# Re-timed software pipeline for the attention and routing phase, with four-deep probability buffers and router ranks evacuated by the Scalar engine

A Trainium2 kernel in raw Bass, reviewed for correctness before it was run.

## The reference

~~~python
import numpy as np
import jax
import jax.numpy as jnp
def _softmax(x, axis=-1):
    return jax.nn.softmax(x, axis=axis)
def _gelu(x):
    return jax.nn.gelu(x, approximate=True)
def _silu(x):
    return jax.nn.silu(x)
def _sigmoid(x):
    return jax.nn.sigmoid(x)
def _layernorm(x, axis=-1, eps=1e-05):
    m = jnp.mean(x, axis=axis, keepdims=True)
    v = jnp.var(x, axis=axis, keepdims=True)
    return (x - m) / jnp.sqrt(v + eps)
def _scatter_add(tgt, idx, src, axis=0):
    return tgt.at[idx].add(src)
def _segment_sum(src, seg, n):
    return jax.ops.segment_sum(src, seg, n)
kernel_name = 'mk_xattn_ffn_d1_seqx_r8_b61e9e'
def setup_inputs(seed: int=0):
    np.random.seed(seed)
    _w = jnp.asarray
    def _rec_inputs():
        import jax
        import jax.numpy as jnp
        _rk = jax.random.key(seed)
        x = -0.0002928 + 1 * jax.random.normal(jax.random.fold_in(_rk, 1), (64, 128, 128), jnp.float32)
        _lenS = 128 - jax.random.randint(jax.random.fold_in(_rk, 7), (64,), 0, max(1, 128 // 4) + 1, jnp.int32)
        _lenS2 = 120 - jax.random.randint(jax.random.fold_in(_rk, 8), (64,), 0, max(1, 120 // 4) + 1, jnp.int32)
        _ctx_1024P = jax.random.normal(jax.random.fold_in(_rk, 11), (64, 16, 128), jnp.float32)
        _ctx_1024c = jax.random.dirichlet(jax.random.fold_in(_rk, 511), 0.3 * jnp.ones((16,), jnp.float32), (64, 120))
        _ctx_1024t = jnp.einsum('bsk,bkd->bsd', _ctx_1024c, _ctx_1024P)
        _ctx_1024t = _ctx_1024t * jax.lax.rsqrt(jnp.mean(jnp.square(_ctx_1024t)) + 1e-12) * 0.953939
        ctx_1024 = -1.39393e-06 + 0.999914 * (_ctx_1024t + 0.3 * jax.random.normal(jax.random.fold_in(_rk, 611), (64, 120, 128), jnp.float32))
        return (x, ctx_1024)
    x, ctx_1024 = _rec_inputs()
    def _L0_xattn_setup():
        import jax, jax.numpy as jnp
        import numpy as np
        D_MODEL = 128
        HEAD = 16
        D_K = D_MODEL // HEAD
        key = jax.random.key(seed)
        ks = jax.random.split(key, 11)
        B, S = (2, 256)
        scale = 1.0 / np.sqrt(D_MODEL)
        inp = {'q': jax.random.normal(ks[0], (B, S, D_MODEL), dtype=jnp.float32), 'k': jax.random.normal(ks[1], (B, S, D_MODEL), dtype=jnp.float32), 'v': jax.random.normal(ks[2], (B, S, D_MODEL), dtype=jnp.float32), 'wq': jax.random.normal(ks[3], (D_MODEL, D_MODEL), dtype=jnp.float32) * scale, 'bq': jnp.zeros((D_MODEL,), dtype=jnp.float32), 'wk': jax.random.normal(ks[4], (D_MODEL, D_MODEL), dtype=jnp.float32) * scale, 'bk': jnp.zeros((D_MODEL,), dtype=jnp.float32), 'wv': jax.random.normal(ks[5], (D_MODEL, D_MODEL), dtype=jnp.float32) * scale, 'bv': jnp.zeros((D_MODEL,), dtype=jnp.float32), 'wo': jax.random.normal(ks[6], (D_MODEL, D_MODEL), dtype=jnp.float32) * scale, 'bo': jnp.zeros((D_MODEL,), dtype=jnp.float32)}
        return inp
    _L0_xattn_all = _L0_xattn_setup()
    _L0_xattn_in = {k: v for k, v in _L0_xattn_all.items() if k in ('wq', 'bq', 'wk', 'bk', 'wv', 'bv', 'wo', 'bo')}
    del _L0_xattn_all
    def _L0_ffn_setup():
        import jax, jax.numpy as jnp
        import numpy as np
        TOP_K = 2
        NUM_EXPERTS = 8
        DIM = 128
        HIDDEN = 352
        BS, SLEN = (2, 128)
        def _grouped_ffn(x, w1, w2, w3, counts):
            num_experts = w1.shape[0]
            ends = jnp.cumsum(counts)
            starts = ends - counts
            t = jnp.arange(x.shape[0])
            out = jnp.zeros((x.shape[0], w2.shape[-1]), x.dtype)
            for e in range(num_experts):
                m = ((t >= starts[e]) & (t < ends[e])).astype(x.dtype)[:, None]
                xe = x * m
                h = jax.nn.silu(xe @ w1[e]) * (xe @ w3[e])
                out = out + h @ w2[e] * m
            return out
        key = jax.random.key(seed)
        k = jax.random.split(key, 5)
        std = 0.02
        return {'x': jax.random.normal(k[0], (BS, SLEN, DIM), jnp.float32), 'gate_w': jax.random.normal(k[1], (NUM_EXPERTS, DIM), jnp.float32) * std, 'expert_bias': jnp.zeros((NUM_EXPERTS,), jnp.float32), 'w1': jax.random.normal(k[2], (NUM_EXPERTS, DIM, HIDDEN), jnp.float32) * std, 'w2': jax.random.normal(k[3], (NUM_EXPERTS, HIDDEN, DIM), jnp.float32) * std, 'w3': jax.random.normal(k[4], (NUM_EXPERTS, DIM, HIDDEN), jnp.float32) * std}
    _L0_ffn_all = _L0_ffn_setup()
    _L0_ffn_in = {k: v for k, v in _L0_ffn_all.items() if k in ('gate_w', 'expert_bias', 'w1', 'w2', 'w3')}
    del _L0_ffn_all
    return {'x': x, 'ctx_1024': ctx_1024, 'L0_xattn_wq': _L0_xattn_in['wq'], 'L0_xattn_bq': _L0_xattn_in['bq'], 'L0_xattn_wk': _L0_xattn_in['wk'], 'L0_xattn_bk': _L0_xattn_in['bk'], 'L0_xattn_wv': _L0_xattn_in['wv'], 'L0_xattn_bv': _L0_xattn_in['bv'], 'L0_xattn_wo': _L0_xattn_in['wo'], 'L0_xattn_bo': _L0_xattn_in['bo'], 'L0_ffn_gate_w': _L0_ffn_in['gate_w'], 'L0_ffn_expert_bias': _L0_ffn_in['expert_bias'], 'L0_ffn_w1': _L0_ffn_in['w1'], 'L0_ffn_w2': _L0_ffn_in['w2'], 'L0_ffn_w3': _L0_ffn_in['w3']}
def reference(x, ctx_1024, L0_xattn_wq, L0_xattn_bq, L0_xattn_wk, L0_xattn_bk, L0_xattn_wv, L0_xattn_bv, L0_xattn_wo, L0_xattn_bo, L0_ffn_gate_w, L0_ffn_expert_bias, L0_ffn_w1, L0_ffn_w2, L0_ffn_w3):
    import jax
    import jax.numpy as jnp
    def _L0_xattn_ref(q, k, v, wq, bq, wk, bk, wv, bv, wo, bo):
        import jax, jax.numpy as jnp
        import numpy as np
        D_MODEL = 128
        HEAD = 16
        D_K = D_MODEL // HEAD
        B, S, _ = q.shape
        def proj(x, w, b):
            y = x @ w.T + b
            return y.reshape(B, -1, HEAD, D_K).transpose(0, 2, 1, 3)
        qh, kh, vh = (proj(q, wq, bq), proj(k, wk, bk), proj(v, wv, bv))
        scores = jnp.einsum('bhqd,bhkd->bhqk', qh, kh) / jnp.sqrt(jnp.float32(D_K))
        probs = jax.nn.softmax(scores, axis=-1)
        ctx = jnp.einsum('bhqk,bhkd->bhqd', probs, vh)
        concat = ctx.transpose(0, 2, 1, 3).reshape(B, S, D_MODEL)
        return concat @ wo.T + bo
    def _L0_ffn_ref(x, gate_w, expert_bias, w1, w2, w3):
        import jax, jax.numpy as jnp
        import numpy as np
        TOP_K = 2
        NUM_EXPERTS = 8
        DIM = 128
        HIDDEN = 352
        BS, SLEN = (2, 128)
        def _grouped_ffn(x, w1, w2, w3, counts):
            num_experts = w1.shape[0]
            ends = jnp.cumsum(counts)
            starts = ends - counts
            t = jnp.arange(x.shape[0])
            out = jnp.zeros((x.shape[0], w2.shape[-1]), x.dtype)
            for e in range(num_experts):
                m = ((t >= starts[e]) & (t < ends[e])).astype(x.dtype)[:, None]
                xe = x * m
                h = jax.nn.silu(xe @ w1[e]) * (xe @ w3[e])
                out = out + h @ w2[e] * m
            return out
        bs, slen, dim = x.shape
        num_experts = gate_w.shape[0]
        xf = x.reshape(bs * slen, dim)
        scores = jax.nn.softmax((xf @ gate_w.T).astype(jnp.float32), axis=-1)
        _, sel = jax.lax.top_k(scores + expert_bias, TOP_K)
        top_scores = jnp.take_along_axis(scores, sel, axis=1).reshape(-1)
        sel_flat = sel.reshape(-1)
        counts = jnp.zeros((num_experts,), jnp.int32).at[sel_flat].add(1)
        order = jnp.argsort(sel_flat, stable=True)
        top_scores_sorted = top_scores[order]
        token_idx = order // TOP_K
        routed = xf[token_idx] * top_scores_sorted[:, None].astype(xf.dtype)
        routed_out = _grouped_ffn(routed, w1, w2, w3, counts)
        out = jnp.zeros_like(xf).at[token_idx].add(routed_out)
        return out.reshape(bs, slen, dim)
    x = x + _L0_xattn_ref(_layernorm(x, axis=-1), ctx_1024, ctx_1024, L0_xattn_wq, L0_xattn_bq, L0_xattn_wk, L0_xattn_bk, L0_xattn_wv, L0_xattn_bv, L0_xattn_wo, L0_xattn_bo)
    x = x + _L0_ffn_ref(_layernorm(x, axis=-1), L0_ffn_gate_w, L0_ffn_expert_bias, L0_ffn_w1, L0_ffn_w2, L0_ffn_w3)
    return x
_drawn_inputs = setup_inputs
def setup_inputs(seed=0):
    import zlib
    import numpy as np
    out = dict(_drawn_inputs(seed))
    spreads = {'L0_xattn_bq': (0.0, 0.374),
     'L0_xattn_bk': (0.0, 0.8),
     'L0_xattn_bv': (0.0, 0.1),
     'L0_xattn_bo': (0.0, 0.1),
     'L0_ffn_expert_bias': (0.0, 0.8)}
    factors = {'L0_ffn_gate_w': 8.0, 'L0_ffn_w1': 8.0, 'L0_ffn_w2': 8.0, 'L0_ffn_w3': 8.0}
    for name, (base, spread) in spreads.items():
        noise = np.random.default_rng([zlib.crc32(name.encode()), seed]).standard_normal(out[name].shape)
        drawn = base * np.exp(spread * noise) if base else spread * noise
        out[name] = jnp.asarray(drawn.astype(out[name].dtype))
    for name, factor in factors.items():
        out[name] = (out[name] * factor).astype(out[name].dtype)
    return out
~~~

## The kernel before

This version passed the check below.

Parts that the change does not touch are left out, as marked.

~~~python
from contextlib import ExitStack
import concourse.bass as bass
from concourse import mybir
F32 = mybir.dt.float32
BF16 = mybir.dt.bfloat16
I32 = mybir.dt.int32
U32 = mybir.dt.uint32
ALU = mybir.AluOpType
ACT = mybir.ActivationFunctionType
AX = mybir.AxisListType
P = 128
HEADS = 16
EPS = 1e-5
class Counter:
    def __init__(self, sem, step=1):
        self.sem, self.step = sem, step
    def done(self, ins):
        ins.then_inc(self.sem, self.step)
    def wait(self, eng, runs):
        if isinstance(runs, int) and runs <= 0:
            return
        eng.wait_ge(self.sem, runs * self.step)
class Ring(Counter):
# ... lines 24 to 28 left out
    def reusable(self, eng, item, q):
        if not (isinstance(item, int) and item < self.n):
            eng.wait_ge(self.sem, (item - q) * (16 * self.per // self.n))
def walk(eng, steps, per, unroll, first, last, low, high, total):
    def one(rnd, phase):
        for g in range(per):
# ... lines 35 to 48 left out
def build(nc, x, ctx_in, wqT, bq, wkT, bk, wvT, bv, woT, bo, gateT, ebias, w1, w2, w3, out):
    B, S, D = x.shape
    K = ctx_in.shape[1]
    DH = D // HEADS
    E, _, HID = w1.shape
    T = B * S
    SCALE = float(DH) ** -0.5
    GROUPS = 4
    HC = (HID + P - 1) // P
    CHUNK = [min(P, HID - c * P) for c in range(HC)]
    CAP = T + P
    NT = 2 * T // P + E - 1
    SPARE = (E - 1) * P
    ROW = D + 1
    NOWHERE = 4 * T
    assert S == P and D == P and HEADS == 4 * GROUPS and DH == 8
    xs_dram = nc.dram_tensor("expert_rows", [E * CAP + SPARE, ROW], F32, kind="Internal").ap()
    y_dram = nc.dram_tensor("expert_results", [2 * T, D], F32, kind="Internal").ap()
    with ExitStack() as stack:
        def sb(name, shape, dt=F32):
            return stack.enter_context(nc.sbuf_tensor(name, shape, dt))
        def ps(name, shape, dt=F32):
            return stack.enter_context(nc.psum_tensor(name, shape, dt))
        names = iter(range(10 ** 6))
        def counter(name, step=1):
            return Counter(stack.enter_context(nc.semaphore(f"{name}_{next(names)}")), step)
        def ring(name, n, per=1):
            return Ring(stack.enter_context(nc.semaphore(name)), n, per)
# ... lines 77 to 81 left out
        w2_s = sb("w2_s", [P, HC, E * D])
        ident = sb("ident", [P, P])
        head1, headmask = sb("head1", [P, HEADS]), sb("headmask", [P, 4])
        before = sb("before", [P, P], BF16)
# ... lines 86 to 91 left out
        XB = 4
        x_s, c_s = sb("x_s", [P, XB, D]), sb("c_s", [P, XB, D])
        x2 = sb("x2", [P, B, D])
        st1, mv1, ve1 = sb("st1", [P, 6]), sb("mv1", [P, 2, 2]), sb("ve1", [P, 2])
        rs1, sh1 = sb("rs1", [P, 2]), sb("sh1", [P, 2])
        st2, mv2, ve2 = sb("st2", [P, 6]), sb("mv2", [P, 2, 2]), sb("ve2", [P, 2])
        rs2, sh2 = sb("rs2", [P, 2]), sb("sh2", [P, 2])
        xn = sb("xn", [P, 2, D])
        xcT = sb("xcT", [P, D + K])
        qT, kz = sb("qT", [P, 2, P]), sb("kz", [P, 2, 4, K])
        v1 = sb("v1", [P, 4, HEADS, DH + 1])
        nmx = sb("nmx", [P, 2, 4])
        prob = sb("prob", [P, 2, 4, K])
        pT = sb("pT", [P, 2, 4, P])
        uT = sb("uT", [P, GROUPS, P])
        rden, on, onT = sb("rden", [P, HEADS]), sb("on", [P, D]), sb("onT", [P, P])
        x2s = sb("x2s", [P, 2, D])
        xn2, xn2T = sb("xn2", [P, 4, D]), sb("xn2T", [P, P])
        lmax, ex, esum = sb("lmax", [P, 1]), sb("ex", [P, 2, E]), sb("esum", [P, 2])
        rsum, biased = sb("rsum", [P, 2]), sb("biased", [P, E])
        top, topi = sb("top", [P, 8]), sb("topi", [P, 8], U32)
        chosen = sb("chosen", [P, 2, 2, E], BF16)
        gate_w, gates = sb("gate_w", [P, 2, E]), sb("gates", [P, 2, 2])
        row_of = sb("row_of", [P, 2, 2, E])
        place_w, places = sb("place_w", [P, 2, E]), sb("places", [P, 2, 2], I32)
        rows = sb("rows", [P, 2, 2, ROW])
        cnt, cnt_i, cnt_j = sb("cnt", [P, E]), sb("cnt_i", [P, E], I32), sb("cnt_j", [P, E], I32)
        ntile, upto, jump = sb("ntile", [P, E]), sb("upto", [P, E]), sb("jump", [P, E])
        tvec, passed, first_row = sb("tvec", [1, NT]), sb("passed", [1, NT]), sb("first_row", [1, NT])
        jumps = sb("jumps", [1, NT])
        t_exp, t_row = sb("t_exp", [1, NT], I32), sb("t_row", [1, NT], I32)
        pad_f, pad_i = sb("pad_f", [P, E]), sb("pad_i", [P, E], I32)
        padding = sb("padding", [P, ROW])
# ... lines 125 to 130 left out
        LG = 4
        ya, yb, tot = sb("ya", [P, 2, LG, D]), sb("yb", [P, 2, LG, D]), sb("tot", [P, 2, LG, D])
        bank = [ps(f"bank{n}", [P, 512]) for n in range(8)]
        score_b, prT_b, u_b, m_a, m_b, m_c = bank[0:2], bank[2:4], bank[4], bank[5], bank[6], bank[7]
        h1_b, h3_b, hT_b, y_b, xT_b = bank[0:2], bank[2:4], bank[4:6], bank[6], bank[7]
        weights, ffn_weights, consts = counter("weights", 16), counter("ffn_weights", 16), counter("consts")
        mask_r, ready, bo_p, bo_ready = (counter(n) for n in ("mask_r", "ready", "bo_p", "bo_ready"))
        spare_r = counter("spare_r", 16)
        c = {n: counter(n) for n in (
            "stats1 var1 eps1 rstd1 shift1 xn xbo ln1T ln1T_e proj qT kz v S max sub exp PT PT_e PV U OT rden on "
            "onT onT_e O x2 keep stats2 var2 eps2 rstd2 shift2 xn2 xn2T xn2T_e logits lmax ex rsum biased top "
            "topi chosen gate_w gates pos row_of place_w places rows1 rows2 placed").split()}
        loads = [ring(f"loads{n}", XB, 2) for n in range(XB)]
        scat = [ring(f"scat{n}", 2, 2) for n in range(2)]
        table, padded, pad_rows = counter("table"), counter("padded", 16), counter("pad_rows")
        f = {n: counter("f_" + n) for n in "xT xT_e where h act hid hT hT_e y y_e".split()}
        tile_in = [ring(f"tile_in{n}", 4) for n in range(4)]
        tile_out = [ring(f"tile_out{n}", 4) for n in range(4)]
        y_in = [ring(f"y_in{n}", 2, 2) for n in range(2)]
        added, total, stored = counter("added"), counter("total"), [ring(f"stored{n}", 2) for n in range(2)]
        block = stack.enter_context(nc.Block())
        N_WEIGHTS, N_FFN, N_CONSTS = 10, 2 + HC, 18
        def batches(eng, steps):
            walk(eng, steps, GROUPS, 4, -3, B + 5, 9, B - 3, B)
        def tiles(eng, steps):
            walk(eng, steps, 1, 4, -2, NT + 1, 6, 6 + (NT - 8) // 4 * 4, NT)
        BY_HEAD = (1,)
        def sub_runs(b, g):
            return (4 - len(BY_HEAD)) * b + sum(j not in BY_HEAD for j in range(g + 1))
        def scores_out(eng, b, g):
            if (g - 2) % 4 in BY_HEAD:
                c["exp"].wait(eng, 4 * b + g - 1)
            else:
                c["sub"].wait(eng, sub_runs(b - (g < 2), (g - 2) % 4))
        def settled(eng):
            eng.nop(nofuse=True)
        def upto_b(n):
            return min(n, B) if isinstance(n, int) else n
        @block.sync
        def _(eng):
# ... lines 171 to 177 left out
            def load(b, q):
                for step in ("xn", "xbo", "ln1T"):
                    c[step].wait(eng, b - XB + 1)
                loads[q].done(eng.dma_start(x_s[:, q, :], x[bass.ds(b, 1), :, :].rearrange("a s d -> (a s) d")))
                loads[q].done(eng.dma_start(c_s[0:K, q, :],
                                            ctx_in[bass.ds(b, 1), :, :].rearrange("a s d -> (a s) d")))
# ... lines 184 to 230 left out
        def _(eng):
            pad_rows.done(eng.memset(padding[:, 0:D], 0.0))
            pad_rows.done(eng.memset(padding[:, D:ROW].bitcast(I32), NOWHERE))
            made = [0]
            def const(ins):
                consts.done(ins)
                made[0] += 1
# ... lines 238 to 253 left out
            const(eng.iota(region[:, :], [[CAP, E]], base=0, channel_multiplier=0,
                           allow_small_or_imprecise_dtypes=True))
            const(eng.iota(row_of[:, 1, 1, :], [[CAP, E]], base=0, channel_multiplier=0,
                           allow_small_or_imprecise_dtypes=True))
            const(eng.iota(place_of[:, :, :], [[P, B], [T, 2]], base=0, channel_multiplier=1))
            const(eng.iota(iota_p[:, :], [[0, 1]], base=0, channel_multiplier=1,
                           allow_small_or_imprecise_dtypes=True))
            const(eng.iota(tvec[:, :], [[1, NT]], base=0, channel_multiplier=0,
                           allow_small_or_imprecise_dtypes=True))
            const(eng.memset(v1[:, :, :, :], 1.0))
            const(eng.memset(hidT[:, :, :, :], 0.0))
            const(eng.memset(xcT[:, :], 0.0))
            assert made[0] == N_CONSTS
            weights.wait(eng, N_WEIGHTS)
            def rstd(n, mv, ve, rs, sh):
                def run(b, q):
                    h = q % 2
                    c[f"var{n}"].wait(eng, b + 1)
                    c["xn" if n == 1 else "xn2"].wait(eng, b - 1)
                    settled(eng)
                    c[f"eps{n}"].done(eng.tensor_scalar(ve[:, h:h + 1], mv[:, h, 1:2], EPS, None, ALU.add))
                    c[f"eps{n}"].wait(eng, b + 1)
                    c[f"rstd{n}"].done(eng.tensor_tensor(rs[:, h:h + 1], ve[:, h:h + 1], minus_half[:, :],
                                                         ALU.pow))
                    c[f"rstd{n}"].wait(eng, b + 1)
                    settled(eng)
                    c[f"shift{n}"].done(eng.tensor_scalar(sh[:, h:h + 1], mv[:, h, 0:1], rs[:, h:h + 1], -1.0,
                                                          ALU.mult, ALU.mult))
                return run
            def keep_input(b, q):
                loads[q].landed(eng, b, q)
                c["xbo"].done(eng.tensor_tensor(x2[:, bass.ds(b, 1), :].rearrange("p a d -> p (a d)"),
                                                x_s[:, q, :], bo_sum[:, :], ALU.add))
            def keep(b, q):
                c["x2"].wait(eng, b + 1)
                settled(eng)
                c["keep"].done(eng.tensor_copy(x2[:, bass.ds(b, 1), :].rearrange("p a d -> p (a d)"),
                                               x2s[:, q % 2, :]))
            def scatter(b, q):
                h = q % 2
                scat[h].reusable(eng, b, h)
                c["gates"].wait(eng, b + 1)
                c["xn2"].wait(eng, b + 1)
                settled(eng)
                for k in range(2):
                    c[f"rows{k + 1}"].done(eng.tensor_scalar(rows[:, h, k, 0:D], xn2[:, q, :],
                                                             gates[:, h, k:k + 1], rsum[:, h:h + 1],
                                                             ALU.mult, ALU.mult))
                c["placed"].done(eng.tensor_copy(
                    rows[:, h, :, D:ROW].bitcast(I32),
                    place_of[:, bass.ds(b, 1), :].rearrange("p a k -> p k a")))
                c["rows2"].wait(eng, b + 1)
                c["placed"].wait(eng, b + 1)
                c["places"].wait(eng, b + 1)
                settled(eng)
                for k in range(2):
                    scat[h].done(eng.indirect_dma_start(
                        xs_dram, bass.IndirectOffsetOnAxis(ap=places[:, h, k:k + 1], axis=0),
                        rows[:, h, k, :], None))
            bo_ready.wait(eng, 1)
            batches(eng, [(-8, rstd(1, mv1, ve1, rs1, sh1)), (9, keep), (10, rstd(2, mv2, ve2, rs2, sh2)),
                          (-7, keep_input), (23, scatter)])
            table.wait(eng, 1)
            for e in range(E):
                padded.done(eng.indirect_dma_start(
                    xs_dram, bass.IndirectOffsetOnAxis(ap=pad_i[:, e:e + 1], axis=0), padding[:, :], None))
            def keep_places(t, q):
                tile_in[q].landed(eng, t, q)
                tile_out[q].reusable(eng, t, q)
                settled(eng)
                f["where"].done(eng.tensor_copy(where[:, q:q + 1], xs[:, q, D:ROW].bitcast(I32)))
# ... lines 325 to 333 left out
        def _(eng):
# ... lines 335 to 341 left out
            bo_p.wait(eng, 1)
            bo_ready.done(eng.tensor_tensor(bo_sum[:, :], bo_b[:, :], m_c[:, 0:D], ALU.add))
            def stats1(b, q):
                loads[q].landed(eng, b, q)
                c["var1"].wait(eng, b)
                settled(eng)
                c["stats1"].done(eng.bn_stats(st1[:, :], x_s[:, q, :]))
            def var1(b, q):
                c["stats1"].wait(eng, b + 1)
                c["xn"].wait(eng, b - 1)
                settled(eng)
                c["var1"].done(eng.bn_aggr(mv1[:, q % 2, :], st1[:, :]))
            def keys(b, q):
                h = q % 2
                c["proj"].wait(eng, b + 1)
# ... lines 357 to 361 left out
            def maxima(g):
                def run(b, q):
                    n, h = 4 * b + g, g % 2
                    c["S"].wait(eng, n + 1)
                    scores_out(eng, b, g)
                    c["max"].done(eng.tensor_reduce(nmx[:, h, :], score_b[h][:, 0:4 * K].rearrange(
                        "p (j k) -> p j k", j=4), AX.X, ALU.max, negate=True))
                return run
            def shifted(g):
                def run(b, q):
                    n, h = 4 * b + g, g % 2
                    c["max"].wait(eng, n + 1)
                    c["PT"].wait(eng, n - 1)
                    c["sub"].done(eng.tensor_tensor(
                        prob[:, h, :, :], score_b[h][:, 0:4 * K].rearrange("p (j k) -> p j k", j=4),
                        nmx[:, h, :].unsqueeze(2).broadcast_to((P, 4, K)), ALU.add))
                return run
            def denominators(b, q):
                c["OT"].wait(eng, b + 1)
                c["on"].wait(eng, b)
                c["rden"].done(eng.reciprocal(rden[:, :].unsqueeze(2), o_all[:, :, DH:DH + 1]))
            def divide(b, q):
                c["rden"].wait(eng, b + 1)
                c["onT"].wait(eng, b)
                c["on"].done(eng.tensor_tensor(on[:, :].rearrange("p (n d) -> p n d", d=DH), o_all[:, :, 0:DH],
                                               rden[:, :].unsqueeze(2).broadcast_to((P, HEADS, DH)), ALU.mult))
            def residual(b, q):
                c["O"].wait(eng, b + 1)
                c["xbo"].wait(eng, b + 1)
                c["keep"].wait(eng, b - 1)
                c["xn2"].wait(eng, b - 1)
                c["x2"].done(eng.tensor_tensor(x2s[:, q % 2, :], m_c[:, 0:D],
                                               x2[:, bass.ds(b, 1), :].rearrange("p a d -> p (a d)"), ALU.add))
            def stats2(b, q):
                c["x2"].wait(eng, b + 1)
                c["var2"].wait(eng, b)
                settled(eng)
                c["stats2"].done(eng.bn_stats(st2[:, :], x2s[:, q % 2, :]))
            def var2(b, q):
                c["stats2"].wait(eng, b + 1)
                c["xn2"].wait(eng, b - 1)
                settled(eng)
                c["var2"].done(eng.bn_aggr(mv2[:, q % 2, :], st2[:, :]))
            def logit_max(b, q):
                c["logits"].wait(eng, b + 1)
                c["ex"].wait(eng, b)
                c["lmax"].done(eng.tensor_reduce(lmax[:, :], m_a[:, 0:E], AX.X, ALU.max, negate=True))
            def share(b, q):
                h = q % 2
                c["ex"].wait(eng, b + 1)
                c["rows2"].wait(eng, b - 1)
                c["rsum"].done(eng.reciprocal(rsum[:, h:h + 1], esum[:, h:h + 1]))
            def bias(b, q):
                h = q % 2
                c["rsum"].wait(eng, b + 1)
                c["topi"].wait(eng, b)
                c["biased"].done(eng.scalar_tensor_tensor(out=biased[:, :], in0=ex[:, h, :],
                                                          scalar=rsum[:, h:h + 1], in1=eb_b[:, :],
                                                          op0=ALU.mult, op1=ALU.add))
            def best(b, q):
                c["biased"].wait(eng, b + 1)
                c["topi"].wait(eng, b)
                settled(eng)
                c["top"].done(eng.max(top[:, :], biased[:, :]))
            def best_index(b, q):
                c["top"].wait(eng, b + 1)
                c["chosen"].wait(eng, b)
                settled(eng)
                c["topi"].done(eng.max_index(topi[:, :], top[:, :], biased[:, :]))
            def one_hot(b, q):
                c["topi"].wait(eng, b + 1)
                c["pos"].wait(eng, b - 1)
                c["place_w"].wait(eng, b - 1)
                c["chosen"].done(eng.tensor_tensor(
                    chosen[:, q % 2, :, :], iota_e[:, :].unsqueeze(1).broadcast_to((P, 2, E)),
                    topi[:, 0:2].unsqueeze(2).broadcast_to((P, 2, E)), ALU.is_equal))
            def gate_parts(b, q):
                h = q % 2
                c["chosen"].wait(eng, b + 1)
                c["gates"].wait(eng, b)
                c["gate_w"].done(eng.tensor_tensor(gate_w[:, :, :], chosen[:, h, :, :],
                                                   ex[:, h, :].unsqueeze(1).broadcast_to((P, 2, E)), ALU.mult))
            def gate_sums(b, q):
                c["gate_w"].wait(eng, b + 1)
                c["rows2"].wait(eng, b - 1)
                c["gates"].done(eng.tensor_reduce(gates[:, q % 2, :], gate_w[:, :, :], AX.X, ALU.add))
            def rank(b, q):
                h = q % 2
                c["pos"].wait(eng, b + 1)
                c["row_of"].wait(eng, b)
                c["place_w"].wait(eng, b - 1)
                c["row_of"].done(eng.tensor_tensor(
                    row_of[:, h, :, :], m_c[:, 0:2 * E].rearrange("p (a e) -> p a e", a=2),
                    row_of[:, 1 - h, 1, :].unsqueeze(1).broadcast_to((P, 2, E)), ALU.add))
            def place_parts(b, q):
                h = q % 2
                c["row_of"].wait(eng, b + 1)
                c["places"].wait(eng, b)
                c["place_w"].done(eng.tensor_tensor(
                    place_w[:, :, :], chosen[:, h, :, :],
                    row_of[:, h, 0, :].unsqueeze(1).broadcast_to((P, 2, E)), ALU.mult))
            def place_sums(b, q):
                h = q % 2
                c["place_w"].wait(eng, b + 1)
                scat[h].reusable(eng, b, h)
                with nc.allow_low_precision(reason="row numbers are whole and below 2**24"):
                    c["places"].done(eng.tensor_reduce(places[:, h, :], place_w[:, :, :], AX.X, ALU.add))
            o_all = m_b[:, :].rearrange("p (n w) -> p n w", w=32)
            batches(eng, [(g, maxima(g)) for g in range(4)] +
                    [(-10, stats1), (7, divide), (9, stats2), (17, bias), (18, best_index), (19, gate_parts),
                     (22, place_parts)] +
                    [(g, shifted(g)) for g in range(4) if g not in BY_HEAD] +
                    [(-9, var1), (-4, keys), (6, denominators), (8, residual), (9, var2), (15, logit_max),
                     (16, share), (17, best), (18, one_hot), (19, gate_sums), (21, rank), (22, place_sums)])
            made = [0]
            def link(ins):
                c["row_of"].done(ins)
                made[0] += 1
                c["row_of"].wait(eng, B + made[0])
            c["row_of"].wait(eng, B)
            c["keep"].wait(eng, B)
            final = row_of[:, (B - 1) % 2, 1, :]
            link(eng.tensor_tensor(cnt[:, :], final, region[:, :], ALU.subtract))
            link(eng.tensor_scalar(cnt_i[:, :], cnt[:, :], float(P - 1), None, ALU.add))
# ... lines 486 to 518 left out
            def add_up(n, q):
# ... lines 520 to 523 left out
                total.done(eng.tensor_tensor(tot[:, q, :, :], tot[:, q, :, :],
                                             x2[:, bass.ds(n * LG, LG), :], ALU.add))
            for n in range(2):
                add_up(n, n)
            with eng.Fori(1, B // LG // 2) as r:
                for q in range(2):
                    add_up(r * 2 + q, q)
        @block.scalar
        def _(eng):
            ready.wait(eng, 2)
            def exps(g):
                def run(b, q):
                    n, h = 4 * b + g, g % 2
                    if g in BY_HEAD:
                        c["max"].wait(eng, n + 1)
                        c["PT"].wait(eng, n - 1)
                        for j in range(4):
                            ins = eng.activation(prob[:, h, j, :], score_b[h][:, j * K:j * K + K], ACT.Exp,
                                                 bias=nmx[:, h, j:j + 1])
                        c["exp"].done(ins)
                    else:
                        c["sub"].wait(eng, sub_runs(b, g))
                        c["exp"].done(eng.activation(prob[:, h, :, :], prob[:, h, :, :], ACT.Exp))
                return run
            def probs(g):
                def run(b, q):
                    n, h = 4 * b + g, g % 2
                    c["PT"].wait(eng, n + 1)
                    c["PV"].wait(eng, n - 1)
                    c["PT_e"].done(eng.activation(pT[0:K, h, :, :],
                                                  prT_b[h][0:K, :].rearrange("k (j t) -> k j t", j=4), ACT.Copy))
                return run
            def inputs(b, q):
                c["ln1T"].wait(eng, b + 1)
                c["proj"].wait(eng, b)
                c["ln1T_e"].done(eng.activation(xcT[:, :], m_a[:, 0:D + K], ACT.Copy))
            def queries(b, q):
                h = q % 2
                c["proj"].wait(eng, b + 1)
                c["S"].wait(eng, 4 * b - 4)
                c["qT"].done(eng.activation(qT[:, h, :], m_a[:, 0:P], ACT.Identity, bias=bqs_s[:, 0:1],
                                            scale=SCALE))
            def values(b, q):
                c["kz"].wait(eng, b + 1)
                c["PV"].wait(eng, 4 * b - 12)
                c["v"].done(eng.activation(v1[0:K, q, :, 0:DH],
                                           m_b[0:K, P:2 * P].rearrange("p (n d) -> p n d", d=DH), ACT.Copy))
            def normalise(n, src, mv_done, dst_ring, dst):
                def run(b, q):
                    h = q % 2
# ... lines 574 to 576 left out
                    else:
                        c["rows2"].wait(eng, b - 3)
                    c[mv_done].done(eng.activation(dst[:, q % dst_ring, :], src(q), ACT.Identity,
                                                   bias=(sh1, sh2)[n - 1][:, h:h + 1],
                                                   scale=(rs1, rs2)[n - 1][:, h:h + 1]))
                return run
            def context(b, q):
                c["PV"].wait(eng, 4 * b + 4)
                c["OT"].wait(eng, b)
                c["U"].done(eng.activation(uT[:, :, :], u_b[:, :].rearrange("p (g t) -> p g t", g=GROUPS),
                                           ACT.Copy))
            def heads(b, q):
                c["onT"].wait(eng, b + 1)
                c["O"].wait(eng, b)
                c["onT_e"].done(eng.activation(onT[:, :], m_c[:, 0:P], ACT.Copy))
            def normed(b, q):
                c["xn2T"].wait(eng, b + 1)
                c["logits"].wait(eng, b)
                c["xn2T_e"].done(eng.activation(xn2T[:, :], m_c[:, 0:P], ACT.Copy))
            def router(b, q):
                h = q % 2
                c["lmax"].wait(eng, b + 1)
                c["gate_w"].wait(eng, b - 1)
                c["ex"].done(eng.activation(ex[:, h, :], m_a[:, 0:E], ACT.Exp, bias=lmax[:, 0:1],
                                            accum_out=esum[:, h:h + 1]))
            batches(eng, [(g, exps(g)) for g in range(4)] + [(g + 1, probs(g)) for g in range(4)] +
                    [(-7, normalise(1, lambda q: x_s[:, q, :], "xn", 2, xn)), (5, context), (7, heads),
                     (11, normalise(2, lambda q: x2s[:, q % 2, :], "xn2", 4, xn2)), (14, normed), (15, router),
                     (-6, inputs), (-4, queries), (-3, values)])
            def tokens(t, q):
                f["xT"].wait(eng, t + 1)
                f["h"].wait(eng, t - 3)
                f["xT_e"].done(eng.activation(xsT[:, q, :], xT_b[:, 0:P], ACT.Copy))
            def silu(t, q):
                h = q % 2
                f["h"].wait(eng, t + 1)
                f["hid"].wait(eng, t - 1)
                f["act"].done(eng.activation(act[:, h, :], h1_b[h][:, 0:HID], ACT.Silu))
            def result(t, q):
                f["y"].wait(eng, t + 1)
                tile_out[q].reusable(eng, t, q)
                f["y_e"].done(eng.activation(y_s[:, q, :], y_b[:, 0:D], ACT.Copy))
            tiles(eng, [(0, silu), (-2, tokens), (2, result)])
            def store(n, q):
# ... lines 621 to 629 left out
        def _(eng):
            ready.wait(eng, 2)
            bo_p.done(eng.matmul(m_c[:, 0:D], bv_s[:, 0:1].broadcast_to((P, P)), wo_s[:, :],
                                 start=True, stop=True))
            bo_ready.wait(eng, 1)
            def inputs(b, q):
                h = q % 2
                c["xn"].wait(eng, b + 1)
                c["qT"].wait(eng, b)
                eng.transpose(m_a[:, 0:D], xn[:, h, :], ident[:, :])
                c["ln1T"].done(eng.transpose(m_a[:, D:D + K], c_s[0:K, q, :], ident[0:K, 0:K]))
            def project(b, q):
                c["ln1T_e"].wait(eng, b + 1)
                c["ex"].wait(eng, b - 4)
                c["on"].wait(eng, b - 2)
                eng.matmul(m_a[:, 0:P], wq_s[:, :], xcT[:, 0:D], start=True, stop=True)
                eng.matmul(m_b[:, 0:K], wk_s[:, :], xcT[:, D:D + K], start=True, stop=True)
                c["proj"].done(eng.matmul(m_b[0:K, P:2 * P], xcT[:, D:D + K], wv_s[:, :], start=True, stop=True))
            def scores(g):
                def run(b, q):
                    n, h = 4 * b + g, g % 2
                    r = slice(32 * g, 32 * g + 32)
                    if g == 0:
                        c["qT"].wait(eng, b + 1)
                        c["kz"].wait(eng, b + 1)
                    scores_out(eng, b, g)
                    c["S"].done(eng.matmul(score_b[h][:, 0:4 * K], qT[r, q % 2, :],
                                           kz[r, q % 2, :, :].rearrange("p j k -> p (j k)"),
                                           start=True, stop=True, tile_position=(32 * g, 0)))
                return run
            def turn(g):
                def run(b, q):
                    n, h = 4 * b + g, g % 2
                    c["exp"].wait(eng, n + 1)
                    c["PT_e"].wait(eng, n - 1)
                    for j in range(4):
                        ins = eng.transpose(prT_b[h][0:K, j * P:j * P + P], prob[:, h, j, :], ident[:, :])
                    c["PT"].done(ins)
                return run
            def mix(g):
                def run(b, q):
                    n, h = 4 * b + g, g % 2
                    c["PT_e"].wait(eng, n + 1)
                    if g == 0:
                        c["v"].wait(eng, b + 1)
                        c["U"].wait(eng, b)
                    for j in range(4):
                        ins = eng.matmul(u_b[32 * j:32 * j + DH + 1, g * P:g * P + P],
                                         v1[0:K, q, 4 * g + j, :], pT[0:K, h, j, :],
                                         start=True, stop=True, tile_position=(0, 32 * j))
                    c["PV"].done(ins)
                return run
            def back(b, q):
                c["U"].wait(eng, b + 1)
                c["kz"].wait(eng, upto_b(b + 3))
                c["v"].wait(eng, upto_b(b + 3))
                for g in range(GROUPS):
                    ins = eng.transpose(m_b[:, g * P:g * P + P], uT[:, g, :], ident[:, :])
                c["OT"].done(ins)
            def heads(b, q):
                c["on"].wait(eng, b + 1)
                c["xn2T_e"].wait(eng, b - 1)
                c["onT"].done(eng.transpose(m_c[:, 0:P], on[:, :], ident[:, :]))
            def out_proj(b, q):
                c["onT_e"].wait(eng, b + 1)
                c["O"].done(eng.matmul(m_c[:, 0:D], onT[:, :], wo_s[:, :], start=True, stop=True))
            def normed(b, q):
                c["xn2"].wait(eng, b + 1)
                c["row_of"].wait(eng, b - 1)
                c["xn2T"].done(eng.transpose(m_c[:, 0:P], xn2[:, q, :], ident[:, :]))
            def router(b, q):
                c["xn2T_e"].wait(eng, b + 1)
                c["ln1T_e"].wait(eng, upto_b(b + 6))
                c["logits"].done(eng.matmul(m_a[:, 0:E], xn2T[:, :], gate_s[:, :], start=True, stop=True))
            def ranks(b, q):
                c["chosen"].wait(eng, b + 1)
                c["x2"].wait(eng, upto_b(b + 4))
                for n, over in enumerate((before, ones)):
                    for k in range(2):
                        ins = eng.matmul(m_c[:, n * E:n * E + E], over[:, :], chosen[:, q % 2, k, :],
                                         start=(k == 0), stop=(k == 1))
                c["pos"].done(ins)
            batches(eng, [(g - 1, scores(g)) for g in range(4)] +
                    [(-4, project), (-6, inputs), (6, back), (7, heads), (8, out_proj), (14, normed),
                     (15, router), (21, ranks)] +
                    [(g + 1, turn(g)) for g in range(4)] + [(g + 2, mix(g)) for g in range(4)])
            table.wait(eng, 1)
            ffn_weights.wait(eng, N_FFN)
            def tokens(t, q):
                tile_in[q].landed(eng, t, q)
                f["xT_e"].wait(eng, t)
                f["xT"].done(eng.transpose(xT_b[:, 0:P], xs[:, q, 0:D], ident[:, :]))
            def up(t, q):
                h = q % 2
# ... lines 724 to 730 left out
            def turn_hidden(t, q):
# ... lines 732 to 734 left out
                for k in range(HC):
                    ins = eng.transpose(hT_b[h][0:CHUNK[k], k * P:k * P + P],
                                        hid[:, h, k * P:k * P + CHUNK[k]], ident[:, :])
                f["hT"].done(ins)
            def down(t, q):
                h = q % 2
# ... lines 741 to 744 left out
                for k in range(HC):
                    ins = eng.matmul(y_b[:, 0:D], hidT[0:CHUNK[k], h, k, :],
                                     w2_s[0:CHUNK[k], k, bass.ds(e * D, D)],
                                     start=(k == 0), stop=(k == HC - 1))
                f["y"].done(ins)
            tiles(eng, [(-2, tokens), (0, up), (1, turn_hidden), (2, down)])
def kernel(**inputs):
# ... lines 752 to 755 left out
    laid = {
        "x": inputs["x"], "ctx_in": inputs["ctx_1024"],
        "wqT": inputs[p + "wq"].T, "bq": inputs[p + "bq"], "wkT": inputs[p + "wk"].T, "bk": inputs[p + "bk"],
        "wvT": inputs[p + "wv"].T, "bv": inputs[p + "bv"], "woT": inputs[p + "wo"].T, "bo": inputs[p + "bo"],
        "gateT": inputs["L0_ffn_gate_w"].T, "ebias": inputs["L0_ffn_expert_bias"],
        "w1": inputs["L0_ffn_w1"], "w2": inputs["L0_ffn_w2"], "w3": inputs["L0_ffn_w3"],
    }
    nc = bacc.Bacc("TRN2", target_bir_lowering=False, num_devices=1)
    arrays, args = {}, {}
    for name, value in laid.items():
        a = np.ascontiguousarray(value)
        arrays[f"in_{name}"] = a
        args[name] = nc.dram_tensor(f"in_{name}", a.shape, mybir.dt.from_np(a.dtype), kind="ExternalInput").ap()
    out = nc.dram_tensor("out_0", laid["x"].shape, F32, kind="ExternalOutput").ap()
# ... lines 770 to 773 left out
~~~

## The change

The change gives the attention and routing pipeline more slack by spreading its steps over more ticks. `prob` and `pT` grow from two to four slots, one per head group, so their reuse waits relax from the previous half to the previous batch. The rank counts move to columns `P:P+2E` of `m_c`, and the Scalar engine copies them into a new SBUF tile `pos`, so the Vector engine no longer reads that bank for ranks. The group handled head by head becomes 3, and the waits on the shared PSUM banks are rewritten for the new order.

~~~diff
--- before.py
+++ after.py
@@ -100,10 +100,10 @@
         xcT = sb("xcT", [P, D + K])
         qT, kz = sb("qT", [P, 2, P]), sb("kz", [P, 2, 4, K])
         v1 = sb("v1", [P, 4, HEADS, DH + 1])
         nmx = sb("nmx", [P, 2, 4])
-        prob = sb("prob", [P, 2, 4, K])
-        pT = sb("pT", [P, 2, 4, P])
+        prob = sb("prob", [P, GROUPS, 4, K])
+        pT = sb("pT", [P, GROUPS, 4, P])
         uT = sb("uT", [P, GROUPS, P])
         rden, on, onT = sb("rden", [P, HEADS]), sb("on", [P, D]), sb("onT", [P, P])
         x2s = sb("x2s", [P, 2, D])
         xn2, xn2T = sb("xn2", [P, 4, D]), sb("xn2T", [P, P])
@@ -111,8 +111,9 @@
         rsum, biased = sb("rsum", [P, 2]), sb("biased", [P, E])
         top, topi = sb("top", [P, 8]), sb("topi", [P, 8], U32)
         chosen = sb("chosen", [P, 2, 2, E], BF16)
         gate_w, gates = sb("gate_w", [P, 2, E]), sb("gates", [P, 2, 2])
+        pos = sb("pos", [P, 2, E])
         row_of = sb("row_of", [P, 2, 2, E])
         place_w, places = sb("place_w", [P, 2, E]), sb("places", [P, 2, 2], I32)
         rows = sb("rows", [P, 2, 2, ROW])
         cnt, cnt_i, cnt_j = sb("cnt", [P, E]), sb("cnt_i", [P, E], I32), sb("cnt_j", [P, E], I32)
@@ -138,9 +139,9 @@
         spare_r = counter("spare_r", 16)
         c = {n: counter(n) for n in (
             "stats1 var1 eps1 rstd1 shift1 xn xbo ln1T ln1T_e proj qT kz v S max sub exp PT PT_e PV U OT rden on "
             "onT onT_e O x2 keep stats2 var2 eps2 rstd2 shift2 xn2 xn2T xn2T_e logits lmax ex rsum biased top "
-            "topi chosen gate_w gates pos row_of place_w places rows1 rows2 placed").split()}
+            "topi chosen gate_w gates pos pos_e row_of place_w places rows1 rows2 placed").split()}
         loads = [ring(f"loads{n}", XB, 2) for n in range(XB)]
         scat = [ring(f"scat{n}", 2, 2) for n in range(2)]
         table, padded, pad_rows = counter("table"), counter("padded", 16), counter("pad_rows")
         f = {n: counter("f_" + n) for n in "xT xT_e where h act hid hT hT_e y y_e".split()}
@@ -150,12 +151,12 @@
         added, total, stored = counter("added"), counter("total"), [ring(f"stored{n}", 2) for n in range(2)]
         block = stack.enter_context(nc.Block())
         N_WEIGHTS, N_FFN, N_CONSTS = 10, 2 + HC, 18
         def batches(eng, steps):
-            walk(eng, steps, GROUPS, 4, -3, B + 5, 9, B - 3, B)
+            walk(eng, steps, GROUPS, 4, -4, B + 5, 8, B - 4, B)
         def tiles(eng, steps):
             walk(eng, steps, 1, 4, -2, NT + 1, 6, 6 + (NT - 8) // 4 * 4, NT)
-        BY_HEAD = (1,)
+        BY_HEAD = (3,)
         def sub_runs(b, g):
             return (4 - len(BY_HEAD)) * b + sum(j not in BY_HEAD for j in range(g + 1))
         def scores_out(eng, b, g):
             if (g - 2) % 4 in BY_HEAD:
@@ -310,10 +311,10 @@
                     scat[h].done(eng.indirect_dma_start(
                         xs_dram, bass.IndirectOffsetOnAxis(ap=places[:, h, k:k + 1], axis=0),
                         rows[:, h, k, :], None))
             bo_ready.wait(eng, 1)
-            batches(eng, [(-8, rstd(1, mv1, ve1, rs1, sh1)), (9, keep), (10, rstd(2, mv2, ve2, rs2, sh2)),
-                          (-7, keep_input), (23, scatter)])
+            batches(eng, [(-10, rstd(1, mv1, ve1, rs1, sh1)), (12, rstd(2, mv2, ve2, rs2, sh2)), (13, keep),
+                          (-11, keep_input), (27, scatter)])
             table.wait(eng, 1)
             for e in range(E):
                 padded.done(eng.indirect_dma_start(
                     xs_dram, bass.IndirectOffsetOnAxis(ap=pad_i[:, e:e + 1], axis=0), padding[:, :], None))
@@ -370,11 +371,11 @@
             def shifted(g):
                 def run(b, q):
                     n, h = 4 * b + g, g % 2
                     c["max"].wait(eng, n + 1)
-                    c["PT"].wait(eng, n - 1)
+                    c["PT"].wait(eng, n - 3)
                     c["sub"].done(eng.tensor_tensor(
-                        prob[:, h, :, :], score_b[h][:, 0:4 * K].rearrange("p (j k) -> p j k", j=4),
+                        prob[:, g, :, :], score_b[h][:, 0:4 * K].rearrange("p (j k) -> p j k", j=4),
                         nmx[:, h, :].unsqueeze(2).broadcast_to((P, 4, K)), ALU.add))
                 return run
             def denominators(b, q):
                 c["OT"].wait(eng, b + 1)
@@ -446,13 +447,13 @@
                 c["rows2"].wait(eng, b - 1)
                 c["gates"].done(eng.tensor_reduce(gates[:, q % 2, :], gate_w[:, :, :], AX.X, ALU.add))
             def rank(b, q):
                 h = q % 2
-                c["pos"].wait(eng, b + 1)
+                c["pos_e"].wait(eng, b + 1)
                 c["row_of"].wait(eng, b)
                 c["place_w"].wait(eng, b - 1)
                 c["row_of"].done(eng.tensor_tensor(
-                    row_of[:, h, :, :], m_c[:, 0:2 * E].rearrange("p (a e) -> p a e", a=2),
+                    row_of[:, h, :, :], pos[:, :, :],
                     row_of[:, 1 - h, 1, :].unsqueeze(1).broadcast_to((P, 2, E)), ALU.add))
             def place_parts(b, q):
                 h = q % 2
                 c["row_of"].wait(eng, b + 1)
@@ -467,13 +468,13 @@
                 with nc.allow_low_precision(reason="row numbers are whole and below 2**24"):
                     c["places"].done(eng.tensor_reduce(places[:, h, :], place_w[:, :, :], AX.X, ALU.add))
             o_all = m_b[:, :].rearrange("p (n w) -> p n w", w=32)
             batches(eng, [(g, maxima(g)) for g in range(4)] +
-                    [(-10, stats1), (7, divide), (9, stats2), (17, bias), (18, best_index), (19, gate_parts),
-                     (22, place_parts)] +
+                    [(-13, stats1), (11, residual), (12, var2), (20, logit_max), (22, bias), (23, best_index),
+                     (24, gate_parts), (26, rank), (27, place_sums), (8, denominators)] +
                     [(g, shifted(g)) for g in range(4) if g not in BY_HEAD] +
-                    [(-9, var1), (-4, keys), (6, denominators), (8, residual), (9, var2), (15, logit_max),
-                     (16, share), (17, best), (18, one_hot), (19, gate_sums), (21, rank), (22, place_sums)])
+                    [(-11, var1), (-2, keys), (8, divide), (11, stats2), (21, share), (22, best),
+                     (23, one_hot), (24, gate_sums), (26, place_parts)])
             made = [0]
             def link(ins):
                 c["row_of"].done(ins)
                 made[0] += 1
@@ -535,23 +536,23 @@
                 def run(b, q):
                     n, h = 4 * b + g, g % 2
                     if g in BY_HEAD:
                         c["max"].wait(eng, n + 1)
-                        c["PT"].wait(eng, n - 1)
+                        c["PT"].wait(eng, n - 3)
                         for j in range(4):
-                            ins = eng.activation(prob[:, h, j, :], score_b[h][:, j * K:j * K + K], ACT.Exp,
+                            ins = eng.activation(prob[:, g, j, :], score_b[h][:, j * K:j * K + K], ACT.Exp,
                                                  bias=nmx[:, h, j:j + 1])
                         c["exp"].done(ins)
                     else:
                         c["sub"].wait(eng, sub_runs(b, g))
-                        c["exp"].done(eng.activation(prob[:, h, :, :], prob[:, h, :, :], ACT.Exp))
+                        c["exp"].done(eng.activation(prob[:, g, :, :], prob[:, g, :, :], ACT.Exp))
                 return run
             def probs(g):
                 def run(b, q):
                     n, h = 4 * b + g, g % 2
                     c["PT"].wait(eng, n + 1)
-                    c["PV"].wait(eng, n - 1)
-                    c["PT_e"].done(eng.activation(pT[0:K, h, :, :],
+                    c["PV"].wait(eng, n - 3)
+                    c["PT_e"].done(eng.activation(pT[0:K, g, :, :],
                                                   prT_b[h][0:K, :].rearrange("k (j t) -> k j t", j=4), ACT.Copy))
                 return run
             def inputs(b, q):
                 c["ln1T"].wait(eng, b + 1)
@@ -592,18 +593,26 @@
             def normed(b, q):
                 c["xn2T"].wait(eng, b + 1)
                 c["logits"].wait(eng, b)
                 c["xn2T_e"].done(eng.activation(xn2T[:, :], m_c[:, 0:P], ACT.Copy))
+            def ranks(b, q):
+                c["pos"].wait(eng, b + 1)
+                c["xn2T"].wait(eng, upto_b(b + 3))
+                c["row_of"].wait(eng, b)
+                c["pos_e"].done(eng.activation(pos[:, :, :],
+                                               m_c[:, P:P + 2 * E].rearrange("p (a e) -> p a e", a=2), ACT.Copy))
             def router(b, q):
                 h = q % 2
                 c["lmax"].wait(eng, b + 1)
                 c["gate_w"].wait(eng, b - 1)
                 c["ex"].done(eng.activation(ex[:, h, :], m_a[:, 0:E], ACT.Exp, bias=lmax[:, 0:1],
                                             accum_out=esum[:, h:h + 1]))
-            batches(eng, [(g, exps(g)) for g in range(4)] + [(g + 1, probs(g)) for g in range(4)] +
-                    [(-7, normalise(1, lambda q: x_s[:, q, :], "xn", 2, xn)), (5, context), (7, heads),
-                     (11, normalise(2, lambda q: x2s[:, q % 2, :], "xn2", 4, xn2)), (14, normed), (15, router),
-                     (-6, inputs), (-4, queries), (-3, values)])
+            batches(eng, [(g, exps(g)) for g in range(4)] +
+                    [(20, router), (-8, normalise(1, lambda q: x_s[:, q, :], "xn", 2, xn)),
+                     (15, normalise(2, lambda q: x2s[:, q % 2, :], "xn2", 4, xn2))] +
+                    [(g + 1, probs(g)) for g in range(4)] +
+                    [(5, context), (9, heads), (16, normed), (24, ranks), (-6, inputs), (-3, queries),
+                     (-2, values)])
             def tokens(t, q):
                 f["xT"].wait(eng, t + 1)
                 f["h"].wait(eng, t - 3)
                 f["xT_e"].done(eng.activation(xsT[:, q, :], xT_b[:, 0:P], ACT.Copy))
@@ -639,9 +648,10 @@
                 eng.transpose(m_a[:, 0:D], xn[:, h, :], ident[:, :])
                 c["ln1T"].done(eng.transpose(m_a[:, D:D + K], c_s[0:K, q, :], ident[0:K, 0:K]))
             def project(b, q):
                 c["ln1T_e"].wait(eng, b + 1)
-                c["ex"].wait(eng, b - 4)
+                c["ex"].wait(eng, b - 5)
+                c["v"].wait(eng, b)
                 c["on"].wait(eng, b - 2)
                 eng.matmul(m_a[:, 0:P], wq_s[:, :], xcT[:, 0:D], start=True, stop=True)
                 eng.matmul(m_b[:, 0:K], wk_s[:, :], xcT[:, D:D + K], start=True, stop=True)
                 c["proj"].done(eng.matmul(m_b[0:K, P:2 * P], xcT[:, D:D + K], wv_s[:, :], start=True, stop=True))
@@ -662,9 +672,9 @@
                     n, h = 4 * b + g, g % 2
                     c["exp"].wait(eng, n + 1)
                     c["PT_e"].wait(eng, n - 1)
                     for j in range(4):
-                        ins = eng.transpose(prT_b[h][0:K, j * P:j * P + P], prob[:, h, j, :], ident[:, :])
+                        ins = eng.transpose(prT_b[h][0:K, j * P:j * P + P], prob[:, g, j, :], ident[:, :])
                     c["PT"].done(ins)
                 return run
             def mix(g):
                 def run(b, q):
@@ -674,9 +684,9 @@
                         c["v"].wait(eng, b + 1)
                         c["U"].wait(eng, b)
                     for j in range(4):
                         ins = eng.matmul(u_b[32 * j:32 * j + DH + 1, g * P:g * P + P],
-                                         v1[0:K, q, 4 * g + j, :], pT[0:K, h, j, :],
+                                         v1[0:K, q, 4 * g + j, :], pT[0:K, g, j, :],
                                          start=True, stop=True, tile_position=(0, 32 * j))
                     c["PV"].done(ins)
                 return run
             def back(b, q):
@@ -688,31 +698,38 @@
                 c["OT"].done(ins)
             def heads(b, q):
                 c["on"].wait(eng, b + 1)
                 c["xn2T_e"].wait(eng, b - 1)
+                c["pos_e"].wait(eng, b - 3)
+                c["x2"].wait(eng, b)
                 c["onT"].done(eng.transpose(m_c[:, 0:P], on[:, :], ident[:, :]))
             def out_proj(b, q):
                 c["onT_e"].wait(eng, b + 1)
                 c["O"].done(eng.matmul(m_c[:, 0:D], onT[:, :], wo_s[:, :], start=True, stop=True))
             def normed(b, q):
                 c["xn2"].wait(eng, b + 1)
-                c["row_of"].wait(eng, b - 1)
+                c["x2"].wait(eng, upto_b(b + 2))
+                c["xn2T_e"].wait(eng, b)
+                c["pos_e"].wait(eng, b - 2)
                 c["xn2T"].done(eng.transpose(m_c[:, 0:P], xn2[:, q, :], ident[:, :]))
             def router(b, q):
                 c["xn2T_e"].wait(eng, b + 1)
-                c["ln1T_e"].wait(eng, upto_b(b + 6))
+                c["ln1T_e"].wait(eng, upto_b(b + 7))
+                c["ex"].wait(eng, b)
                 c["logits"].done(eng.matmul(m_a[:, 0:E], xn2T[:, :], gate_s[:, :], start=True, stop=True))
             def ranks(b, q):
                 c["chosen"].wait(eng, b + 1)
                 c["x2"].wait(eng, upto_b(b + 4))
+                c["xn2T_e"].wait(eng, upto_b(b + 2))
+                c["pos_e"].wait(eng, b)
                 for n, over in enumerate((before, ones)):
                     for k in range(2):
-                        ins = eng.matmul(m_c[:, n * E:n * E + E], over[:, :], chosen[:, q % 2, k, :],
+                        ins = eng.matmul(m_c[:, P + n * E:P + n * E + E], over[:, :], chosen[:, q % 2, k, :],
                                          start=(k == 0), stop=(k == 1))
                 c["pos"].done(ins)
             batches(eng, [(g - 1, scores(g)) for g in range(4)] +
-                    [(-4, project), (-6, inputs), (6, back), (7, heads), (8, out_proj), (14, normed),
-                     (15, router), (21, ranks)] +
+                    [(-3, project), (-6, inputs), (7, back), (9, heads), (10, out_proj), (24, ranks),
+                     (16, normed), (19, router)] +
                     [(g + 1, turn(g)) for g in range(4)] + [(g + 2, mix(g)) for g in range(4)])
             table.wait(eng, 1)
             ffn_weights.wait(eng, N_FFN)
             def tokens(t, q):
~~~

## The check

The check is the build for the chip, then a run in the instruction-level simulator with its race detector on. The run must end, and the outputs must be finite and agree with the reference within bounds. The ways it can end:

A. it passes
B. a data race: two accesses to the same memory (SBUF, PSUM or DRAM) that nothing orders, a PSUM bank conflict among them
C. a semaphore race: a wait that different increments can meet, or an increment or clear that is not ordered with a wait and can change what the wait sees
D. deadlock or hang: instructions wait on each other for ever, whether the build finds the cycle, the simulator stops, or the run times out
E. NaN or inf turns up in an output or on the way
F. wrong values: finite, but they differ from the reference by more than the check allows
G. a read of memory that was never written or still holds another tile's data, or an access out of bounds
H. the build refuses the kernel: no space, an operand or instruction that the hardware rules do not allow, or a check of the builder such as low-precision accumulation
I. the chip stops the program with an error

## The review, before the run

A step at offset `o` for batch b runs in tick 4b+o. Within a tick, each engine follows its own list order.

**Round bounds.** The smallest offset is -13, which falls in round -4, the new `first`. The largest is 27, so batch B-1 runs in round B+5. `last` must be inclusive, because `tiles` ends at NT+1 and `(2, result)` needs round NT+1. The rolled loop covers rounds 8 to 59, 52 rounds, divisible by 4. Offset -13 reaches b=63 at most. Offset 27 starts at b=2, where `scat[h].reusable` waits for 32, one batch of two DMAs. No symbolic wait goes negative, and no `upto_b` target in the loop exceeds 62.

**`m_c` (least trust).** In round r the order is PE ranks(r-6), PE normed(r-4), the two Scalar reads, heads(r-2), out_proj(r-2), residual(r-2).
- ranks waits x2(r-3), xn2T_e(r-5) and pos_e(r-7), so every earlier reader is done.
- normed waits x2(r-3), xn2T_e(r-5) and pos_e(r-7).
- Scalar ranks waits `c["xn2T"].wait(eng, upto_b(b + 3))`, which is normed(r-4). PE's writes up to that transpose are therefore done before the read, and the next PE writer waits on `pos_e` for it.
- heads waits xn2T_e(r-4), pos_e(r-6) and x2(r-3); out_proj waits onT_e.
- Once heads has run out, the next ranks(r-5) still waits pos_e(r-6) and xn2T_e(r-4), and it precedes normed in the PE list.
- The transpose after ranks clears written-bits but keeps data. `project` and `inputs` already rely on this.

**`m_a`.** The order is project(r+1), inputs(r+2), router(r-4), ex(r-4), project(r+2).
- inputs waits qT(r+1). router waits ln1T_e(r+2) through `b + 7`. project waits ex through `b - 5`.
- At r=B-2, inputs(B) does not exist, so it cannot order router(B-6) after queries(B-1). `scores(0)` of batch B-1 comes first in that PE tick and waits qT(B-1), which closes the gap.

**`m_b`.** project(r+1) waits on(r-2) and the added v(r); back(r-1) waits kz(r+1) and v(r+1). After the last project, heads(b) waits on(b) before back(b+1).

**Score banks.** With `BY_HEAD = (3,)`, scores(b,1) waits exp ≥ 4b, which is exp(b-1,3). Groups 0, 2 and 3 wait sub ≥ 3b, 3b+1 and 3b+2, matching the three subs per batch. `nmx` is covered by the same waits in `maxima`.

**`prob`, `pT`.** The slot is `g`, so the previous user is n-4. `PT ≥ n-3` and `PV ≥ n-3` mean exactly that. `prT_b` stays two deep with `PT_e ≥ n-1`.

**`pos`.** It has one slot. Scalar ranks waits row_of ≥ b, and rank waits pos_e ≥ b+1.

**Other buffers.**
- `xn2` (4 slots): norm2(b) at 4b+15 waits rows2(b-4), issued at 4b+11.
- `x2s`: residual waits keep(b-2) and xn2(b-2).
- `chosen`, `ex`, `rsum`, `gates`, `row_of`, `places`: existing waits name the right previous batch.

**Deadlock.** Every PE wait names an earlier tick, for example back(b) at 4b+7 on v(b+2) at 4b+6, and router at 4b+19 on ln1T_e(b+6) at 4b+18. Vector's cross-engine waits name earlier ticks, and its self-waits name earlier ticks or, within a tick, earlier list entries. Across engines, Scalar and Pool wait within a tick only on PE and Vector. No cycle exists. Load b needs ln1T(b-4) at 4b-22, well before stats1(b) at 4b-13.

**Phase change.** Bank 7 becomes `xT_b` after `table`. That follows row_of(B-1), which follows pos_e(B-1).

**Space, shapes, numerics.** The change adds about 8 KB of SBUF per partition; the visible tiles leave ample room in what the Trainium skill's "SBUF — State Buffer" page gives as usable. Columns 128 to 143 fit the bank. One more semaphore is used. The counts are small integers, so an fp32 copy keeps them.

The remaining risk is in the elided lines: the body of `walk`, the waits in `keys`, and the load schedule.

A 0.85, B 0.05, C 0.01, D 0.04, E 0.01, F 0.02, G 0.01, H 0.01, I 0.00
Forecast: A

## The result

The version passed the check.

## Which parts matter

Each of these was run through the same check:

- the change without its part at lines 552 to 605 (from `c["PV"].wait(eng, n - 1)`) of the kernel before: read memory that it had not written, or went out of bounds ("RuntimeError: Attempt to read data for sbuf tensor pT (id: 51) accessed memory that's uninitialized")
- the change without its part at lines 643 to 692 (from `c["ex"].wait(eng, b - 4)`) of the kernel before: failed with a data race ("PsumBankConflict: PSUM bank conflict (core 0): PE WRITE(bank6) and the earlier Activation READ(bank6) both use PSUM bank 6, partitions 0-31, and nothing orders them: the earlier instruction is Activation instruction #6 and engine PE is only synchronized with Activation instructions through #5. Two engines may not access one 2048-byte PSUM bank within the same 32-partition quadrant at the same time, reads included and whether or not their bytes overlap (here partitions 0-119 on Activation and 0-127 on PE): the bank is one single-ported RAM per partition a")
- the change without its part at lines 698 to 714 (from `c["row_of"].wait(eng, b - 1)`) of the kernel before: deadlocked ("DeadlockException: Deadlock detected! / simulate(): machine quiescent with 13 timeline(s) still parked — deadlock: /   core 0 I-1510: parked on SemWait { wait: SyncWait { sync_type: semaphore, id: 121, ant_name: Some("S_21"), wait_mode: sem_ge_imm, wait_value: Some(9), wait_reg: None }, receive_overhead_ns: 11 }")

## Why

A step at offset `o` for batch b runs in tick 4b+o. Inside a tick, each engine follows its own list. Three runs with a part left out show where this re-timing is tight.

**Four slots for `prob` and `pT`.** Writers and readers must index by the same `g`. Without the Scalar part, `probs` writes `pT` by `h`, slots 0 and 1 only, while `mix` reads `pT[0:K, g, j, :]`. The run stopped on `pT`: "accessed memory that's uninitialized". In the full change, `c["PV"].wait(eng, n - 3)` and `c["PT"].wait(eng, n - 3)` name n-4, the slot's previous user.

**Bank 6, `m_b`.** Before, `values(b)` ran at 4b-3, ahead of Scalar `inputs(b+1)` at 4b-2. `project`'s wait on `ln1T_e` therefore covered the read by `values` without naming it. Now `(-2, values)` falls in the same tick as `inputs(b+1)` and is listed after it, so that cover is gone.

The added `c["v"].wait(eng, b)` restores it. Without that part the run reported a bank 6 conflict with Activation instruction #6, PE being synchronized only through #5. Counted from one, Scalar issues norm(0), inputs(0), norm(1), queries(0), inputs(1), values(0). So #5 is what `project(1)` waits for, and #6 is the read left uncovered. The 120 partitions reported on Activation match `m_b[0:K, P:2 * P]`.

**`back` against `values`.** The third run keeps the old PE list, in which `back(0)` is in tick 6, ahead of `turn(1)` of batch 1 in that tick. `back(0)` waits v ≥ 3, which is `values(2)`, Scalar tick 6. In Scalar's list for that tick, `probs(1)` of batch 1 comes before `values(2)` and waits for that turn. So PE at `back(0)` waits for Scalar, and Scalar at `probs` waits for a turn behind `back(0)`.

The printed wait fits. Counting `counter` calls, `S_21` is the counter `S`, and value 9 is `maxima` of batch 2, group 0. Its `scores` is PE tick 7, behind the stuck `back(0)`. In the full change `(7, back)` falls after that turn, so this cycle does not form.

**Bank 7, `m_c`.** Explicit waits order the PE writes after the Scalar and Vector reads: `c["x2"].wait(eng, upto_b(b + 2))` and `c["pos_e"].wait(eng, b - 2)` in `normed`, and `c["pos_e"].wait(eng, b)` in `ranks`. The Scalar copy waits `c["xn2T"].wait(eng, upto_b(b + 3))`, and the next PE writer, `heads` or, once those have run out, `ranks`, waits on `pos_e` for that copy, so PE is not writing while it reads. Columns from `P` keep the counts clear of the transpose in columns 0 to 127.

**Bank 5, `m_a`.** `router` moved later, so `project` waits `b - 5` for `ex`. By code order `b - 4` would name ex(b-5), whose logits PE issues two ticks after that `project`. That is a deadlock by reasoning, not run alone.

**Not settled.** Each left-out part bundles several edits, so only the first failure is attributed. The separate need for each `m_c` wait, `BY_HEAD = (3,)` and the Vector and Pool offsets were not run alone. The body of `keys` is partly left out, so the count to `maxima` assumes it did not block earlier.

## On a chip

The pass does not settle accuracy on a chip: a near tie in the top-2 routing could fall the other way there. Nothing shown measures how near those ties are, or whether the new timing is faster.

## The review in hindsight

The review forecast a pass, and it was right. Two of its steps are confirmed by runs. For `m_b` it listed "the added v(r)" among `project`'s waits; without that part, bank 6 conflicts. For deadlock it checked "back(b) at 4b+7 on v(b+2) at 4b+6"; with the old PE list, `back` falls in 4b+6 and the run deadlocks. Its statement that slot `g` makes the previous user n-4 rests on all sides sharing `g`, which the first run bears out.

It named `m_c` as least trusted; the two PE-side runs stopped first around `m_b` and `back`, which says nothing about `m_c`, since each run shows only its first failure. A small gap: it did not say why the `v` wait had become necessary: `values` had moved behind the next batch's `inputs` in Scalar's program order, so the `ln1T_e` wait no longer implied it.

## What to carry to other kernels

When a software pipeline is re-timed, look for orderings that were only implied by one engine's program order. A step that moves behind another on its engine loses the cover of a wait on that other step; check whether anything else still orders it, and give it a wait of its own if nothing does.

For every moved step that waits across engines, check its place inside the tick as well as the tick: two engines can each put the step the other needs behind their own wait. When a buffer gains slots, change the index in every writer and reader together with the reuse wait.
